# A change to a kernel

A Trainium2 kernel in raw Bass. Each change is traced through the code before it is run; then its result is given, and at the end why.

## The inputs

The reference program's inputs, by name, type and shape:

~~~text
x: float32 [4096, 64]
adj: int32 [4096, 4096]
L0_gnn_W: float32 [64, 64]
L0_gnn_a: float32 [128, 1]
L1_gnn_weight_w: float32 [64, 64]
L1_gnn_weight_a: float32 [128, 1]
L1_gnn_bias: float32 [64]
L2_gnn_W: float32 [64, 64]
L2_gnn_a: float32 [128, 1]
L3_gnn_W: float32 [64, 64]
L3_gnn_a: float32 [128, 1]
~~~

## The kernel

This version passes the check below. Parts that the changes do not touch are left out, as marked.

~~~python
from contextlib import ExitStack
import numpy as np
import concourse.bass as bass
from concourse import mybir
ALU = mybir.AluOpType
ACT = mybir.ActivationFunctionType
AX = mybir.AxisListType.X
F32 = mybir.dt.float32
F16 = mybir.dt.float16
BF16 = mybir.dt.bfloat16
I32 = mybir.dt.int32
P = 128
N = 4096
F = 64
TILES = N // P
LAYERS = 4
ALPHA = [0.2, 0.01, 0.2, 0.01]
ELU = [True, False, True, True]
BIAS_LAYER = 1
EPS = 1e-5
MASKED = -1e30
FLOOR = -1e20
BITS = 16
WORDS = N // BITS
WORDS_C = P // BITS
TCOL = F
SCOL = F + 1
WX = F + 2
UNIT = 64
UNITS = [24, 11, 9, 8, 7, 7, 6, 6] + [5] * 4 + [4] * 12 + [3] * 8
ROOM = [96] + [16] * 19 + [8] * 12
_UBASE = [sum(UNITS[:k]) for k in range(TILES + 1)]
OFFSET = [_UBASE[k] * UNIT % P for k in range(TILES)]
FIRST = [_UBASE[k] * UNIT // P for k in range(TILES + 1)]
CHUNKS = [-(-(OFFSET[k] + UNITS[k] * UNIT) // P) for k in range(TILES)]
PLACE = [sum(CHUNKS[:k]) for k in range(TILES + 1)]
NCH = FIRST[TILES]
assert _UBASE[TILES] * UNIT % P == 0
MAXC = max(CHUNKS)
MAXR = max(ROOM)
TILES_OF_CHUNK = [[k for k in range(TILES) if FIRST[k] <= c < FIRST[k] + CHUNKS[k]] for c in range(NCH)]
OWN = [sum(1 for t in TILES_OF_CHUNK if t[0] == k) for k in range(TILES)]
CENTER = N // 2
BATCHES = [(0, 1), (1, 3)] + [(k, 4) for k in range(4, TILES - 4, 4)] + [(TILES - 4, 2), (TILES - 2, 2)]
BMAX = 4
PART = 16
PART_ROOM = 24
LANES = max(ROOM) // PART
for _k, _n in BATCHES:
    assert len(set(ROOM[_k:_k + _n])) == 1 and OFFSET[_k] == 0
MAXB = max(n * ROOM[k] for k, n in BATCHES)
MAXBC = max(sum(CHUNKS[k:k + n]) for k, n in BATCHES)
CODE_BANKS = 3
GATHER_START = 3
GATHER_SHARE = 4
GROUP = 4
GROUPS = TILES // GROUP
SEG = 4
SEGS = []
for _k in range(TILES):
    for _c in range(0, CHUNKS[_k], SEG):
        SEGS.append((_k, _c, min(SEG, CHUNKS[_k] - _c)))
NSEG = len(SEGS)
SEG0 = [min(q for q in range(NSEG) if SEGS[q][0] == k) for k in range(TILES)]
SEGN = [sum(1 for s in SEGS if s[0] == k) for k in range(TILES)]
GROUP_END = [SEG0[g * GROUP + GROUP - 1] + SEGN[g * GROUP + GROUP - 1] for g in range(GROUPS)]
RING = 12
TRING = 8
LAG = {"spread": 0, "slope": 1, "mask": 2, "exp": 2, "turn": 3, "copy_turned": 4, "aggregate": 4,
       "combine": 5, "elu": 6, "center": 7, "rstd": 8, "scale": 10, "turn_x": 11, "copy_x": 12,
       "project": 14, "copy_wh": 15, "own": 15}
ROUNDS = TILES + max(LAG.values())
def tile_of(stage, i):
    k = i - LAG[stage]
    return k if 0 <= k < TILES else None
def segs(k):
    return () if k is None else range(SEG0[k], SEG0[k] + SEGN[k])
def group_of(stage, i):
    k = i - LAG[stage]
    return k // GROUP if 0 <= k < TILES and k % GROUP == GROUP - 1 else None
CONST_WIDTHS = [P, P, P, WORDS_C + 1, NCH, MAXR, BITS, TILES, 2 * TILES]
def pieces(b):
    k0, n = BATCHES[b]
    per = 512 // (ROOM[k0] + 1)
    total = FIRST[k0 + n] - FIRST[k0]
    return [(c, min(per, total - c)) for c in range(0, total, per)]
PIECE0 = [sum(len(pieces(j)) for j in range(b)) for b in range(len(BATCHES) + 1)]
def gat_kernel(nc, x_in, adj, adj_t, weights, bias, consts, out):
    with ExitStack() as ctx:
        def sb(name, shape, dt):
            return ctx.enter_context(nc.sbuf_tensor(name, shape, dt))
        def bank(name):
            return ctx.enter_context(nc.psum_tensor(name, [P, 512], F32))
        def sem(name):
            return ctx.enter_context(nc.semaphore(name))
        table = [nc.dram_tensor(f"table{l}", [N, WX], F32, kind="Internal").ap() for l in range(LAYERS)]
        packed = sb("packed", [P, sum(CONST_WIDTHS)], F32)
        ident, ones, before_f, packer_f, slot_col, room_row, bit_next, half_less, limits_row = [
            packed[:, sum(CONST_WIDTHS[:i]):sum(CONST_WIDTHS[:i + 1])] for i in range(len(CONST_WIDTHS))]
        limits = limits_row.rearrange("p (a k) -> p a k", a=2)
        before = sb("before", [P, P], BF16)
# ... lines 102 to 112 left out
        bias_sb = sb("bias_sb", [P, F], F32)
        x = sb("x", [P, TILES, F], F32)
        wh = sb("wh", [P, TILES, WX], F32)
        xt = sb("xt", [F, 2, GROUP * P], F32)
# ... lines 117 to 142 left out
        lonely = sb("lonely", [P, TILES], F32)
# ... lines 144 to 152 left out
        seg_sum = sb("seg_sum", [P, NSEG], F32)
        sloped_own = sb("sloped_own", [P, TILES], F32)
        row_max = sb("row_max", [P, TILES], F32)
        neg_max = sb("neg_max", [P, TILES], F32)
        den = sb("den", [P, GROUP], F32)
        num, res, low, elow = [key[:, i // 2, 2 * (i % 2):2 * (i % 2) + 2, :].rearrange(
            "p a (j f) -> p a j f", j=GROUP) for i in range(4)]
        lone_rows = arena[:, 3, 0:TILES * F].bitcast(F32).rearrange("p (k f) -> p k f", k=TILES)
        stats = sb("stats", [P, GROUP, 6], F32)
        mean_var = sb("mean_var", [P, 2, GROUP, 2], F32)
        stat = sb("stat", [P, 2, GROUP], F32)
        var = sb("var", [P, 2, GROUP], F32)
        rstd = sb("rstd", [P, 2, GROUP], F32)
# ... lines 166 to 172 left out
        agg_ps = banks[4:6]
        xt_ps = wh_ps = banks[7]
# ... lines 175 to 206 left out
        x_made = sem("x_made")
# ... lines 208 to 210 left out
        wh_copied = sem("wh_copied")
        written = sem("written")
# ... lines 213 to 216 left out
        slope_made = sem("slope_made")
# ... lines 218 to 223 left out
        aggregated = sem("aggregated")
        agg_read = sem("agg_read")
        den_made = sem("den_made")
        res_made = sem("res_made")
        low_made = sem("low_made")
        elow_made = sem("elow_made")
        var_made = sem("var_made")
        ln_made = sem("ln_made")
        rstd_made = sem("rstd_made")
        stored = sem("stored")
# ... lines 234 to 252 left out
        NLOAD = 4
        block = ctx.enter_context(nc.Block())
        tab_v = [t.rearrange("(p k) f -> p k f", p=P) for t in table]
        def tcol_wide(ap):
            return ap.broadcast_to([P, P])
        @block.sync
        def _(sp):
            sp.dma_start(wx[:, :, :], weights).then_inc(loaded, 16)
            sp.dma_start(packed[:, :], consts["packed"]).then_inc(loaded, 16)
            sp.dma_start(fix_f[:, :], consts["fix"]).then_inc(loaded, 16)
            sp.dma_start(bit_mask[:, :], consts["bit_mask"]).then_inc(loaded, 16)
            for k in range(TILES):
                if k >= 3:
                    sp.wait_ge(mask_made, k - 2)
                sp.dma_start(arena[:, k % 3, :], adj_t[k]).then_inc(adj_loaded[k % 3], 16)
                if k == 0:
                    sp.dma_start(x[:, :, :], x_in).then_inc(x_loaded, 16)
                    sp.dma_start(slot_row[:, :], consts["slot_row"]).then_inc(slots_loaded, 16)
                    sp.dma_start(bias_sb[:, :], bias.rearrange("(o f) -> o f", o=1).broadcast_to([P, F])).then_inc(
                        slots_loaded, 16)
            sp.wait_ge(flag_made, 1)
            over_flag = sp.value_load(flag[0:1, 0:1], min_val=0, max_val=1)
            with sp.If(over_flag == 0):
                for l in range(LAYERS):
                    for g in range(GROUPS):
                        if l < LAYERS - 1:
                            n = (l + 1) * GROUPS + g
                            sp.wait_ge(wh_copied, n + 1)
                            sp.dma_start(tab_v[l + 1][:, g * GROUP:(g + 1) * GROUP, :],
                                         wh[:, g * GROUP:(g + 1) * GROUP, :]).then_inc(written, 16)
                        else:
                            sp.wait_ge(x_made, l * GROUPS + g + 1)
                            sp.dma_start(out[:, g * GROUP:(g + 1) * GROUP, :],
                                         x[:, g * GROUP:(g + 1) * GROUP, :]).then_inc(stored, 16)
                sp.wait_ge(stored, 16 * GROUPS)
                sp.wait_ge(written, 16 * (1 + (LAYERS - 1) * GROUPS))
            with sp.Else():
                for l in range(LAYERS):
                    with sp.Fori(0, TILES) as k:
                        sp.wait_ge(d_x, l * TILES + k + 1)
                        sp.dma_start(arena[:, 0, :], adj[bass.ts(k, P), :]).then_inc(d_adj, 16)
                sp.wait_ge(d_x, LAYERS * TILES + 1)
                sp.dma_start(out, x[:, :, :]).then_inc(stored, 16)
                sp.wait_ge(stored, 16)
                sp.wait_ge(written, 16)
        @block.gpsimd
        def _(pool):
            def slot_rows(b):
                k0, n = BATCHES[b]
                if b >= 1:
                    pool.wait_ge(penalty_made, b)
                    pool.wait_ge(list_made, PIECE0[b])
                for k in range(k0, k0 + n):
                    at, w = (PLACE[k] - PLACE[k0]) * P, CHUNKS[k] * P
                    pool.wait_ge(signed, k + 1)
                    nc.gpsimd.tensor_tensor(inrow[:, at:at + w], begun[:, at:at + w], ended[:, at:at + w],
                                            ALU.subtract).then_inc(slots_made, 1)
            def columns(b):
                k0, n = BATCHES[b]
                places = n * ROOM[k0]
                wide = [P, places, BITS]
                pool.wait_ge(word_made, b + 1)
                nc.gpsimd.tensor_copy(word_f[:, 0:places], word[:, 0:places]).then_inc(word_turned, 1)
                pool.wait_ge(word_turned, b + 1)
                if b >= 1:
                    pool.wait_ge(col_used, b)
                nc.gpsimd.tensor_tensor(colv[:, 0:places * BITS].rearrange("p (r b) -> p r b", b=BITS),
                                        word_f[:, 0:places].unsqueeze(2).broadcast_to(wide),
                                        bit_next[:, :].unsqueeze(1).broadcast_to(wide), ALU.add).then_inc(col_made, 1)
            def gather(l, k, c):
                pool.indirect_dma_start(
                    out=xg[:, c, :], out_offset=None, in_=table[l][:, :],
                    in_offset=bass.IndirectOffsetOnAxis(ap=index[:, c:c + 1], axis=0),
                ).then_inc(gathered[k], 16)
            def gather_some(count, made):
                for c in range(started[0], min(started[0] + count, FIRST[BATCHES[made][0]] if made < len(BATCHES) else NCH)):
                    k = TILES_OF_CHUNK[c][0]
                    b = [b for b, (k0, n) in enumerate(BATCHES) if k0 <= k < k0 + n][0]
                    if started[0] == 0 or c == FIRST[BATCHES[b][0]]:
                        pool.wait_ge(index_made, b + 1)
                    gather(0, k, c)
                    started[0] += 1
            started = [0]
            pool.wait_ge(loaded, 16 * NLOAD)
            for b in range(len(BATCHES)):
                if b == GATHER_START:
                    pool.wait_ge(written, 16)
                if b >= 1:
                    slot_rows(b - 1)
# ... lines 342 to 346 left out
            gather_some(NCH, len(BATCHES))
            pool.wait_ge(flag_made, 1)
            over_flag = pool.value_load(flag[0:1, 0:1], min_val=0, max_val=1)
            with pool.If(over_flag == 0):
                for l in range(1, LAYERS):
                    pool.wait_ge(written, 16 * (1 + l * GROUPS))
                    for k in range(TILES):
                        if k % GROUP == 0:
                            pool.wait_ge(aggregated, (l - 1) * NSEG + GROUP_END[k // GROUP])
                        for c in range(FIRST[k] + CHUNKS[k] - OWN[k], FIRST[k] + CHUNKS[k]):
                            gather(l, k, c)
            with pool.Else():
                for k in range(TILES):
                    pool.wait_ge(gathered[k], 16 * OWN[k])
        @block.tensor
        def _(pe):
            def turn_rows(n, g, bank_free):
                if n >= 1:
                    pe.wait_ge(bank_free, n)
                for j in range(GROUP):
                    t = nc.tensor.transpose(xt_ps[0:F, j * P:(j + 1) * P], x[:, g * GROUP + j, :], ident[:, :])
                t.then_inc(xt_made, 1)
            def project_rows(n, l, dst=wh_ps):
                pe.wait_ge(xt_copied, n + 1)
                if n >= 1:
                    pe.wait_ge(wh_copied, n)
                for j in range(GROUP):
                    t = nc.tensor.matmul(dst[:, j * WX:(j + 1) * WX], xt[:, n % 2, j * P:(j + 1) * P],
                                         wx[:, l, :], start=True, stop=True)
                t.then_inc(wh_made, 1)
            def sum_rows(l):
                pe.wait_ge(xt_copied, (l + 1) * GROUPS)
                pe.wait_ge(wh_copied, (l + 1) * GROUPS)
                for g in range(GROUPS):
                    t = nc.tensor.matmul(wh_ps[:, 0:F], xsum[:, g:g + 1].broadcast_to([F, P]), wx[:, l, 0:F],
                                         start=(g == 0), stop=(g == GROUPS - 1))
                t.then_inc(sum_made, 1)
            pe.wait_ge(loaded, 16 * NLOAD)
            for l in range(LAYERS):
                if l >= 1:
                    pe.wait_ge(wx_copied, l)
                nc.tensor.transpose(xt_ps[0:F, 0:F], wx[:, l, 0:F], ident[0:F, 0:F]).then_inc(wt_done, 1)
                pe.wait_ge(wt_copied, l + 1)
                nc.tensor.matmul(wh_ps[0:F, 0:2], wt[:, :], wx[:, l, F:WX], start=True, stop=True).then_inc(wa_done, 1)
            pe.wait_ge(wx_copied, LAYERS)
            pe.wait_ge(cast_made, 1)
            def pack(k):
                pe.wait_ge(mask_made, k + 1)
                if k >= CODE_BANKS:
                    pe.wait_ge(codes_read, k - CODE_BANKS + 1)
                codes = codes_ps[k % CODE_BANKS]
                w = WORDS_C + 1
                nc.tensor.matmul(codes[:, 0:TILES * w], ones_b[0:3, :], fix[:, :], start=True, stop=False)
                for c in range(TILES):
                    t = nc.tensor.matmul(codes[:, c * w:(c + 1) * w], masks[:, k % 2, c * P:(c + 1) * P],
                                         packer[:, :], start=False, stop=(c == TILES - 1))
                t.then_inc(codes_made, 1)
            def first_slots(b):
                pe.wait_ge(deg_made, b + 1)
                nc.tensor.matmul(off_ps[:, 0:BATCHES[b][1]], before[:, :], degb[:, 0:BATCHES[b][1]],
                                 start=True, stop=True).then_inc(off_made, 1)
# ... lines 408 to 444 left out
            with pe.If(over_flag == 0):
                def spread(l, q):
# ... lines 447 to 450 left out
                    if n >= len(score_ps):
                        pe.wait_ge(masked, n - len(score_ps) + 1)
                    c1 = FIRST[k] + c0
                    at = (PLACE[k] + c0) * P
# ... lines 455 to 461 left out
                def turn(l, q):
                    k, c0, m = SEGS[q]
                    n = l * NSEG + q
                    pe.wait_ge(exped, n + 1)
                    if n >= 2:
                        pe.wait_ge(turned_copied, n - 1)
                    for c in range(m):
                        t = nc.tensor.transpose(turned_ps[n % 2][:, c * P:(c + 1) * P],
                                                score[:, n % RING, c * P:(c + 1) * P], ident[:, :])
                    t.then_inc(turned, 1)
                def aggregate(l, q):
                    k, c0, m = SEGS[q]
                    n = l * NSEG + q
                    ng = l * GROUPS + k // GROUP
                    if k % GROUP == 0 and c0 == 0 and ng >= 2:
                        pe.wait_ge(agg_read, ng - 1)
                    pe.wait_ge(turned_copied, n + 1)
                    for c in range(m):
                        t = nc.tensor.matmul(agg_ps[ng % 2][:, (k % GROUP) * F:(k % GROUP + 1) * F],
                                             slots_t[:, n % TRING, c * P:(c + 1) * P],
                                             xg[:, FIRST[k] + c0 + c, 0:F],
                                             start=(c0 + c == 0), stop=(c0 + c == CHUNKS[k] - 1))
                    t.then_inc(aggregated, 1)
                for l in range(LAYERS):
                    if l >= 1:
                        sum_rows(l)
                    for i in range(ROUNDS):
# ... lines 489 to 496 left out
                        if g is not None and l < LAYERS - 1:
                            pe.wait_ge(x_made, l * GROUPS + g + 1)
                            if g == 0:
                                pe.wait_ge(sum_copied, l + 1)
# ... lines 501 to 503 left out
            with pe.Else():
                for l in range(LAYERS):
                    if l > 0:
                        pe.wait_ge(d_x, l * TILES + 1)
                        for g in range(GROUPS):
                            turn_rows(l * GROUPS + g, g, wh_copied)
                            project_rows(l * GROUPS + g, l)
                    pe.wait_ge(wh_copied, (l + 1) * GROUPS)
                    for k in range(TILES):
                        n = l * TILES + k
                        if n >= 2:
                            pe.wait_ge(d_trow_copied, n - 1)
                        nc.tensor.transpose(banks[2 + n % 2][:, 0:P], tcol_wide(wh[:, k, TCOL:TCOL + 1]),
                                            ident[:, :]).then_inc(d_trow, 1)
                    with pe.Fori(0, TILES) as k:
                        pe.wait_ge(d_exp, l * TILES + k + 1)
# ... lines 520 to 530 left out
                            if c4 == TILES // 4 - 1:
                                t.then_inc(d_agg, 1)
        @block.scalar
        def _(sc):
            def copy_wh(n, g, src=wh_ps):
                sc.wait_ge(wh_made, n + 1)
                nc.scalar.copy(wh[:, g * GROUP:(g + 1) * GROUP, :],
                               src[:, 0:GROUP * WX].rearrange("p (j f) -> p j f", j=GROUP)).then_inc(wh_copied, 1)
            def copy_xt(n):
                sc.wait_ge(xt_made, n + 1)
                if n >= 2:
                    sc.wait_ge(wh_made, n - 1)
                nc.scalar.activation(xt[:, n % 2, :], xt_ps[0:F, :], ACT.Copy,
                                     accum_out=xsum[:, n % GROUPS:n % GROUPS + 1]).then_inc(xt_copied, 1)
            def estimate_rstd(h, n, scale, asked, logged, answered, count):
                sc.wait_ge(asked, count)
                nc.scalar.activation(rstd[:, h, 0:n], var[:, h, 0:n], ACT.Ln, scale=scale).then_inc(logged, 1)
                sc.wait_ge(logged, count)
                nc.scalar.activation(rstd[:, h, 0:n], rstd[:, h, 0:n], ACT.Exp, scale=-0.5).then_inc(answered, 1)
            nc.scalar.preload_act_table_set("natural_log_exp_and_others")
            for l in range(LAYERS):
                sc.wait_ge(wt_done, l + 1)
                if l >= 1:
                    sc.wait_ge(wa_done, l)
                nc.scalar.copy(wt[:, :], xt_ps[0:F, 0:F]).then_inc(wt_copied, 1)
            def make_mask(k):
                sc.wait_ge(adj_loaded[k % 3], 16 * (k // 3 + 1))
                if k >= 2:
                    sc.wait_ge(codes_made, k - 1)
                nc.scalar.activation(masks[:, k % 2, :], arena[:, k % 3, :], ACT.Sign, bias=half[:, :]).then_inc(mask_made, 1)
# ... lines 561 to 573 left out
            for b in range(len(BATCHES) + 1):
                if b < len(BATCHES):
                    k0, n = BATCHES[b]
                    for k in range(k0, k0 + n):
# ... lines 578 to 582 left out
                        if k == GROUPS + 1:
                            sc.wait_ge(wh_copied, GROUPS)
                            sc.dma_start(tab_v[0], wh[:, :, :]).then_inc(written, 16)
                if b >= 1:
                    slot_signs(b - 1)
            sc.wait_ge(flag_made, 1)
            over_flag = sc.value_load(flag[0:1, 0:1], min_val=0, max_val=1)
            with sc.If(over_flag == 0):
                def slope(l, q):
                    k, c0, m = SEGS[q]
                    n = l * NSEG + q
                    sc.wait_ge(score_made, n + 1)
                    if n >= RING:
                        sc.wait_ge(turned, n - RING + 1)
                    if k % GROUP == 0 and c0 == 0:
                        sc.wait_ge(slope_made, l * GROUPS + k // GROUP + 1)
                    nc.scalar.activation(score[:, n % RING, 0:m * P], score_ps[n % len(score_ps)][:, 0:m * P], ACT.Relu,
                                         bias=sloped_own[:, k:k + 1], scale=ALPHA[l] - 1.0).then_inc(sloped, 1)
                def exponentials(l, q):
                    k, c0, m = SEGS[q]
                    n = l * NSEG + q
                    sc.wait_ge(max_made, l * TILES + k + 1)
                    s = score[:, n % RING, 0:m * P]
                    nc.scalar.activation(s, s, ACT.Exp, bias=neg_max[:, k:k + 1],
                                         accum_out=seg_sum[:, q:q + 1]).then_inc(exped, 1)
                def copy_turned(l, q):
                    k, c0, m = SEGS[q]
                    n = l * NSEG + q
                    sc.wait_ge(turned, n + 1)
                    if n >= TRING:
                        sc.wait_ge(aggregated, n - TRING + 1)
                    nc.scalar.copy(slots_t[:, n % TRING, 0:m * P], turned_ps[n % 2][:, 0:m * P]).then_inc(turned_copied, 1)
                def elu_part(l, g):
                    sc.wait_ge(agg_read, l * GROUPS + g + 1)
                    nc.scalar.activation(elow[:, g % 2, :, :], num[:, g % 2, :, :], ACT.Exp).then_inc(elow_made, 1)
                for l in range(LAYERS):
                    for i in range(ROUNDS):
                        for q in segs(tile_of("copy_turned", i)):
                            copy_turned(l, q)
                        g = group_of("copy_wh", i)
                        if g is not None and l < LAYERS - 1:
                            copy_wh((l + 1) * GROUPS + g, g)
                        g = group_of("copy_x", i)
                        if g is not None and l < LAYERS - 1:
                            copy_xt((l + 1) * GROUPS + g)
                        for q in segs(tile_of("slope", i)):
                            slope(l, q)
                        g = group_of("rstd", i)
                        if g is not None:
                            estimate_rstd(g % 2, GROUP, -2.0, var_made, ln_made, rstd_made, l * GROUPS + g + 1)
                        g = group_of("elu", i)
                        if g is not None and ELU[l]:
                            elu_part(l, g)
                        for q in segs(tile_of("exp", i)):
                            exponentials(l, q)
            with sc.Else():
                e = 0
                for l in range(LAYERS):
# ... lines 641 to 651 left out
                    with sc.Fori(0, TILES) as k:
                        sc.wait_ge(d_x, l * TILES + k + 1)
                        nc.scalar.activation(z, arena[:, 3, :].bitcast(F32), ACT.Identity,
                                             bias=sloped_own[:, bass.ds(k, 1)], scale=ALPHA[l]).then_inc(d_z, 1)
                        sc.wait_ge(d_max, l * TILES + k + 1)
                        nc.scalar.activation(z, arena[:, 1, :].bitcast(F32), ACT.Exp, bias=neg_max[:, 0:1],
                                             accum_out=seg_sum[:, 0:1]).then_inc(d_exp, 1)
                        for c4 in range(TILES // 4):
                            sc.wait_ge(d_turned, (l * TILES + k) * (TILES // 4) + c4 + 1)
                            nc.scalar.copy(dense_t[:, :], turned_ps[0][:, :]).then_inc(d_turned_copied, 1)
                        sc.wait_ge(d_low, l * TILES + k + 1)
                        nc.scalar.activation(elow[:, 0, 0, :], low[:, 0, 0, :], ACT.Exp).then_inc(d_elow, 1)
                        estimate_rstd(0, 1, 1.0, d_var, d_ln, d_rstd, l * TILES + k + 1)
        @block.vector
        def _(v):
            steps = [0]
            def link(ins):
                steps[0] += 1
                ins.then_inc(dve, 1)
                v.wait_ge(dve, steps[0])
            def copy_wh(n, g):
                v.wait_ge(wh_made, n + 1)
                nc.vector.tensor_copy(wh[:, g * GROUP:(g + 1) * GROUP, :],
                                      wh_ps[:, 0:GROUP * WX].rearrange("p (j f) -> p j f", j=GROUP)).then_inc(wh_copied, 1)
            nc.vector.memset(half[:, :], -0.5)
            v.wait_ge(loaded, 16 * NLOAD)
            for dst, src in [(packer, packer_f), (fix, fix_f), (ones_b, ones), (before, before_f), (ident_b, ident)]:
                t = nc.vector.tensor_copy(dst[:, :], src[:, :])
            t.then_inc(cast_made, 1)
            for l in range(LAYERS):
                v.wait_ge(wa_done, l + 1)
                nc.vector.tensor_copy(wx[:, l, TCOL:TCOL + 1], wh_ps[0:F, 1:2])
                nc.vector.tensor_copy(wx[:, l, SCOL:SCOL + 1], wh_ps[0:F, 0:1]).then_inc(wx_copied, 1)
            lane = [(dve, 0)] * max(BMAX, LANES)
            counts = {}
            def ready(j=None):
                for at in set(lane if j is None else [lane[j]]):
                    if at[1] > 0:
                        v.wait_ge(*at)
            def done(ins, j=None, signal=None):
                signal = signal or dve
                if signal is dve:
                    steps[0] += 1
                    count = steps[0]
                else:
                    count = counts[signal] = counts.get(signal, 0) + 1
                ins.then_inc(signal, 1)
                for t in range(len(lane)) if j is None else [j]:
                    lane[t] = (signal, count)
            def first_round(k, j, room):
                v.wait_ge(codes_made, k + 1)
                both = codes_ps[k % CODE_BANKS][:, 0:TILES * (WORDS_C + 1)].rearrange("p (c w) -> p c w", w=WORDS_C + 1)
                words = both[:, :, 0:WORDS_C]
                found = top[:, j * room:j * room + 8]
                done(nc.vector.max(out=found, in_=words), j)
                done(nc.vector.tensor_reduce(deg[:, k:k + 1], both[:, :, WORDS_C], AX, ALU.add), j,
                     codes_read if room == 8 else None)
                if room > 8:
                    ready(j)
                    done(nc.vector.match_replace(out=key[:, 0, j, :].rearrange("p (c w) -> p c w", w=WORDS_C),
                                                 in_to_replace=found, in_values=words, imm_value=0.0), j, codes_read)
# ... lines 713 to 808 left out
            nc.vector.tensor_reduce(over_sum[:, :], over[:, :, :].rearrange("p a b -> p (a b)"), AX,
                                    ALU.add).then_inc(over_made, 1)
            v.wait_ge(over_summed, 1)
            nc.vector.tensor_scalar(flag[0:1, 0:1], off_ps[0:1, 0:1], 0.0, None, ALU.is_gt).then_inc(flag_made, 1)
            v.wait_ge(flag_made, 1)
            over_flag = v.value_load(flag[0:1, 0:1], min_val=0, max_val=1)
            def center(link, h, n, asked):
                wide = [P, n, F]
                y, st, sq = res[:, h, 0:n, :], stat[:, h, 0:n], num[:, h, 0:n, :]
                link(nc.vector.tensor_reduce(st, y, AX, ALU.add))
                link(nc.vector.tensor_scalar(st, st, -1.0 / F, None, ALU.mult))
                link(nc.vector.tensor_tensor(y, y, st.unsqueeze(2).broadcast_to(wide), ALU.add))
                link(nc.vector.tensor_tensor(sq, y, y, ALU.mult))
                link(nc.vector.tensor_reduce(st, sq, AX, ALU.add))
                nc.vector.tensor_scalar(var[:, h, 0:n], st, 1.0 / F, EPS, ALU.mult, ALU.add).then_inc(asked, 1)
            def scale_rows(link, h, n, xs, answered, count, last):
                y, st, r, va = res[:, h, 0:n, :], stat[:, h, 0:n], rstd[:, h, 0:n], var[:, h, 0:n]
                v.wait_ge(answered, count)
                link(nc.vector.tensor_tensor(st, r, r, ALU.mult))
                link(nc.vector.tensor_tensor(st, st, va, ALU.mult))
                link(nc.vector.tensor_scalar(st, st, -0.5, 1.5, ALU.mult, ALU.add))
                link(nc.vector.tensor_tensor(st, st, r, ALU.mult))
                last(nc.vector.tensor_tensor(xs, y, st.unsqueeze(2).broadcast_to([P, n, F]), ALU.mult))
            with v.If(over_flag == 0):
                def slope(l, g):
                    k = g * GROUP
                    nc.vector.tensor_scalar(sloped_own[:, k:k + GROUP], wh[:, k:k + GROUP, SCOL], ALPHA[l] - 1.0, None,
                                            ALU.mult).then_inc(slope_made, 1)
                def mask_scores(l, k):
                    for q in segs(k):
                        _, c0, m = SEGS[q]
                        n = l * NSEG + q
                        y = score[:, n % RING, 0:m * P]
                        v.wait_ge(sloped, n + 1)
                        nc.vector.tensor_tensor_reduce(out=y, in0=score_ps[n % len(score_ps)][:, 0:m * P], in1=y, scale=1.0,
                                                       scalar=MASKED, op0=ALU.add, op1=ALU.max,
                                                       accum_out=seg_max[:, q:q + 1]).then_inc(masked, 1)
                    q = SEG0[k]
                    v.wait_ge(masked, l * NSEG + q + SEGN[k])
                    rm = seg_max[:, q:q + 1]
                    if SEGN[k] > 1:
                        rm = row_max[:, k:k + 1]
                        link(nc.vector.tensor_reduce(rm, seg_max[:, q:q + SEGN[k]], AX, ALU.max))
                    nc.vector.tensor_scalar(neg_max[:, k:k + 1], rm, FLOOR, -1.0, ALU.max, ALU.mult).then_inc(max_made, 1)
                def combine(l, g):
                    k0, h = g * GROUP, g % 2
                    y = num[:, h, :, :]
                    v.wait_ge(aggregated, l * NSEG + GROUP_END[g])
                    several = max(SEGN[k0:k0 + GROUP]) > 1
                    if several:
                        for j in range(GROUP):
                            q, n = SEG0[k0 + j], SEGN[k0 + j]
                            t = nc.vector.tensor_reduce(den[:, j:j + 1], seg_sum[:, q:q + n], AX, ALU.add)
                        link(t)
                    src = den[:, :] if several else seg_sum[:, SEG0[k0]:SEG0[k0] + GROUP]
                    link(nc.vector.tensor_tensor(den[:, :], src, lonely[:, k0:k0 + GROUP], ALU.add))
                    link(nc.vector.reciprocal(den[:, :], den[:, :]))
                    for j in range(GROUP):
                        t = nc.vector.scalar_tensor_tensor(
                            out=y[:, j, :], in0=agg_ps[(l * GROUPS + g) % 2][:, j * F:(j + 1) * F],
                            scalar=den[:, j:j + 1], in1=lone_rows[:, k0 + j, :], op0=ALU.mult, op1=ALU.add)
                    t.then_inc(agg_read, 1)
                    v.wait_ge(agg_read, l * GROUPS + g + 1)
                    xs = x[:, k0:k0 + GROUP, :]
                    if l == BIAS_LAYER:
                        link(nc.vector.tensor_tensor(y, y, bias_sb[:, :].unsqueeze(1).broadcast_to([P, GROUP, F]), ALU.add))
                    if ELU[l]:
                        nc.vector.scalar_tensor_tensor(out=res[:, h, :, :], in0=y, scalar=0.0, in1=xs,
                                                       op0=ALU.max, op1=ALU.add).then_inc(res_made, 1)
                    else:
                        nc.vector.tensor_tensor(res[:, h, :, :], y, xs, ALU.add).then_inc(res_made, 1)
                def norm_stats(l, g):
                    h = g % 2
                    y = res[:, h, :, :]
                    v.wait_ge(res_made, l * GROUPS + g + 1)
                    if ELU[l]:
                        v.wait_ge(elow_made, sum(ELU[:l]) * GROUPS + g + 1)
                        link(nc.vector.scalar_tensor_tensor(out=y, in0=elow[:, h, :, :], scalar=1.0, in1=y,
                                                            op0=ALU.min, op1=ALU.add))
                    for j in range(GROUP):
                        t = nc.vector.bn_stats(out=stats[:, j, :], in_=y[:, j, :])
                    link(t)
                    for j in range(GROUP):
                        t = nc.vector.bn_aggr(out=mean_var[:, h, j, :], in_=stats[:, j, :])
                    link(t)
                    nc.vector.tensor_scalar(var[:, h, :], mean_var[:, h, :, 1], -0.5, -0.5 * EPS, ALU.mult,
                                            ALU.add).then_inc(var_made, 1)
                    nc.vector.tensor_tensor(y, y, mean_var[:, h, :, 0].unsqueeze(2).broadcast_to([P, GROUP, F]),
                                            ALU.subtract).then_inc(centered, 1)
                def norm_rows(l, g):
                    h = g % 2
                    st, r = stat[:, h, :], rstd[:, h, :]
                    v.wait_ge(rstd_made, l * GROUPS + g + 1)
                    link(nc.vector.tensor_tensor(st, r, r, ALU.mult))
                    link(nc.vector.tensor_tensor(st, st, var[:, h, :], ALU.mult))
                    link(nc.vector.scalar_tensor_tensor(out=st, in0=st, scalar=1.5, in1=r, op0=ALU.add, op1=ALU.mult))
                    v.wait_ge(centered, l * GROUPS + g + 1)
                    nc.vector.tensor_tensor(x[:, g * GROUP:(g + 1) * GROUP, :], res[:, h, :, :],
                                            st.unsqueeze(2).broadcast_to([P, GROUP, F]), ALU.mult).then_inc(x_made, 1)
                for l in range(LAYERS):
                    for i in range(ROUNDS):
                        if l == 0 and i == 0:
                            v.wait_ge(wh_copied, GROUPS)
                            for g in range(GROUPS):
                                slope(0, g)
                        if i == 0:
                            v.wait_ge(sum_made, l + 1)
                            nc.vector.tensor_scalar(sum_wh[:, :], wh_ps[:, 0:F], 1.0 / N, None,
                                                    ALU.mult).then_inc(sum_copied, 1)
                            v.wait_ge(sum_copied, l + 1)
                            link(nc.vector.tensor_tensor(lone_rows[:, :, :],
# ... lines 920 to 934 left out
                        if g is not None and l < LAYERS - 1:
                            v.wait_ge(wh_copied, (l + 1) * GROUPS + g + 1)
                            slope(l + 1, g)
            with v.Else():
                nc.vector.memset(stat[:, 0, 0:1], 0.0).then_inc(d_x, 1)
                v.wait_ge(d_x, 1)
                for l in range(LAYERS):
# ... lines 942 to 952 left out
                        def dlink(ins):
                            n[0] += 1
                            ins.then_inc(d_dve, 1)
                            v.wait_ge(d_dve, (l * TILES + k) * per + n[0])
# ... lines 957 to 980 left out
                        def last(ins):
                            ins.then_inc(d_x, 1)
                            v.wait_ge(d_x, l * TILES + k + 2)
# ... lines 984 to 998 left out
    def rows(a):
        return np.broadcast_to(np.asarray(a), (P, len(a)))
# ... lines 1001 to 1009 left out
def kernel(x, adj, L0_gnn_W, L0_gnn_a, L1_gnn_weight_w, L1_gnn_weight_a, L1_gnn_bias,
# ... lines 1011 to 1025 left out
    for name, a in feeds.items():
        a = _np.ascontiguousarray(a)
        arrays[f"in_{name}"] = a
        aps[name] = nc.dram_tensor(f"in_{name}", a.shape, _mybir.dt.from_np(a.dtype), kind="ExternalInput").ap()
    out = nc.dram_tensor("out_x", (P, TILES, F), _mybir.dt.float32, kind="ExternalOutput").ap()
# ... lines 1031 to 1035 left out
~~~

## The check

Each version is built for the chip and then run in the instruction-level simulator with its race detector on. The run must end, and the outputs must be finite and agree with the reference within bounds. A version can fail by a data race, a semaphore race, a deadlock, NaN or inf, wrong values, a read of memory that it has not written, or a refusal by the build. The simulator fills memory that was never written with NaN and refuses most reads of bytes that still belong to an earlier tile.

## Change 1, to the kernel above

~~~diff
--- before.py
+++ after.py
@@ -54,7 +54,9 @@
 GATHER_START = 3
 GATHER_SHARE = 4
 GROUP = 4
-GROUPS = TILES // GROUP
+START = list(range(0, TILES - GROUP + 1, GROUP)) + [TILES - 2, TILES]
+GROUPS = len(START) - 1
+GROUP_OF = [max(g for g in range(GROUPS) if START[g] <= k) for k in range(TILES)]
 SEG = 4
 SEGS = []
 for _k in range(TILES):
@@ -63,21 +65,23 @@
 NSEG = len(SEGS)
 SEG0 = [min(q for q in range(NSEG) if SEGS[q][0] == k) for k in range(TILES)]
 SEGN = [sum(1 for s in SEGS if s[0] == k) for k in range(TILES)]
-GROUP_END = [SEG0[g * GROUP + GROUP - 1] + SEGN[g * GROUP + GROUP - 1] for g in range(GROUPS)]
+GROUP_END = [SEG0[START[g + 1] - 1] + SEGN[START[g + 1] - 1] for g in range(GROUPS)]
 RING = 12
 TRING = 8
 LAG = {"spread": 0, "slope": 1, "mask": 2, "exp": 2, "turn": 3, "copy_turned": 4, "aggregate": 4,
        "combine": 5, "elu": 6, "center": 7, "rstd": 8, "scale": 10, "turn_x": 11, "copy_x": 12,
        "project": 14, "copy_wh": 15, "own": 15}
-ROUNDS = TILES + max(LAG.values())
+ROUNDS = GROUPS * GROUP + max(LAG.values())
 def tile_of(stage, i):
     k = i - LAG[stage]
     return k if 0 <= k < TILES else None
 def segs(k):
     return () if k is None else range(SEG0[k], SEG0[k] + SEGN[k])
 def group_of(stage, i):
-    k = i - LAG[stage]
-    return k // GROUP if 0 <= k < TILES and k % GROUP == GROUP - 1 else None
+    for g in range(GROUPS):
+        if i == (g + 1) * GROUP - 1 + LAG[stage]:
+            return g
+    return None
 CONST_WIDTHS = [P, P, P, WORDS_C + 1, NCH, MAXR, BITS, TILES, 2 * TILES]
 def pieces(b):
     k0, n = BATCHES[b]
@@ -278,12 +282,12 @@
                         if l < LAYERS - 1:
                             n = (l + 1) * GROUPS + g
                             sp.wait_ge(wh_copied, n + 1)
-                            sp.dma_start(tab_v[l + 1][:, g * GROUP:(g + 1) * GROUP, :],
-                                         wh[:, g * GROUP:(g + 1) * GROUP, :]).then_inc(written, 16)
+                            sp.dma_start(tab_v[l + 1][:, START[g]:START[g + 1], :],
+                                         wh[:, START[g]:START[g + 1], :]).then_inc(written, 16)
                         else:
                             sp.wait_ge(x_made, l * GROUPS + g + 1)
-                            sp.dma_start(out[:, g * GROUP:(g + 1) * GROUP, :],
-                                         x[:, g * GROUP:(g + 1) * GROUP, :]).then_inc(stored, 16)
+                            sp.dma_start(out[:, START[g]:START[g + 1], :],
+                                         x[:, START[g]:START[g + 1], :]).then_inc(stored, 16)
                 sp.wait_ge(stored, 16 * GROUPS)
                 sp.wait_ge(written, 16 * (1 + (LAYERS - 1) * GROUPS))
             with sp.Else():
@@ -351,8 +355,8 @@
                 for l in range(1, LAYERS):
                     pool.wait_ge(written, 16 * (1 + l * GROUPS))
                     for k in range(TILES):
-                        if k % GROUP == 0:
-                            pool.wait_ge(aggregated, (l - 1) * NSEG + GROUP_END[k // GROUP])
+                        if k in START:
+                            pool.wait_ge(aggregated, (l - 1) * NSEG + GROUP_END[GROUP_OF[k]])
                         for c in range(FIRST[k] + CHUNKS[k] - OWN[k], FIRST[k] + CHUNKS[k]):
                             gather(l, k, c)
             with pool.Else():
@@ -363,14 +367,15 @@
             def turn_rows(n, g, bank_free):
                 if n >= 1:
                     pe.wait_ge(bank_free, n)
-                for j in range(GROUP):
-                    t = nc.tensor.transpose(xt_ps[0:F, j * P:(j + 1) * P], x[:, g * GROUP + j, :], ident[:, :])
+                for j in range(START[g + 1] - START[g]):
+                    t = nc.tensor.transpose(xt_ps[0:F, j * P:(j + 1) * P], x[:, START[g] + j, :], ident[:, :])
                 t.then_inc(xt_made, 1)
             def project_rows(n, l, dst=wh_ps):
                 pe.wait_ge(xt_copied, n + 1)
                 if n >= 1:
                     pe.wait_ge(wh_copied, n)
-                for j in range(GROUP):
+                g = n % GROUPS
+                for j in range(START[g + 1] - START[g]):
                     t = nc.tensor.matmul(dst[:, j * WX:(j + 1) * WX], xt[:, n % 2, j * P:(j + 1) * P],
                                          wx[:, l, :], start=True, stop=True)
                 t.then_inc(wh_made, 1)
@@ -472,12 +477,13 @@
                 def aggregate(l, q):
                     k, c0, m = SEGS[q]
                     n = l * NSEG + q
-                    ng = l * GROUPS + k // GROUP
-                    if k % GROUP == 0 and c0 == 0 and ng >= 2:
+                    ng = l * GROUPS + GROUP_OF[k]
+                    j = k - START[GROUP_OF[k]]
+                    if k in START and c0 == 0 and ng >= 2:
                         pe.wait_ge(agg_read, ng - 1)
                     pe.wait_ge(turned_copied, n + 1)
                     for c in range(m):
-                        t = nc.tensor.matmul(agg_ps[ng % 2][:, (k % GROUP) * F:(k % GROUP + 1) * F],
+                        t = nc.tensor.matmul(agg_ps[ng % 2][:, j * F:(j + 1) * F],
                                              slots_t[:, n % TRING, c * P:(c + 1) * P],
                                              xg[:, FIRST[k] + c0 + c, 0:F],
                                              start=(c0 + c == 0), stop=(c0 + c == CHUNKS[k] - 1))
@@ -534,13 +540,14 @@
         def _(sc):
             def copy_wh(n, g, src=wh_ps):
                 sc.wait_ge(wh_made, n + 1)
-                nc.scalar.copy(wh[:, g * GROUP:(g + 1) * GROUP, :],
-                               src[:, 0:GROUP * WX].rearrange("p (j f) -> p j f", j=GROUP)).then_inc(wh_copied, 1)
+                nc.scalar.copy(wh[:, START[g]:START[g + 1], :],
+                               src[:, 0:(START[g + 1] - START[g]) * WX].rearrange("p (j f) -> p j f", f=WX)).then_inc(wh_copied, 1)
             def copy_xt(n):
                 sc.wait_ge(xt_made, n + 1)
                 if n >= 2:
                     sc.wait_ge(wh_made, n - 1)
-                nc.scalar.activation(xt[:, n % 2, :], xt_ps[0:F, :], ACT.Copy,
+                w = (START[n % GROUPS + 1] - START[n % GROUPS]) * P
+                nc.scalar.activation(xt[:, n % 2, 0:w], xt_ps[0:F, 0:w], ACT.Copy,
                                      accum_out=xsum[:, n % GROUPS:n % GROUPS + 1]).then_inc(xt_copied, 1)
             def estimate_rstd(h, n, scale, asked, logged, answered, count):
                 sc.wait_ge(asked, count)
@@ -594,8 +601,8 @@
                     sc.wait_ge(score_made, n + 1)
                     if n >= RING:
                         sc.wait_ge(turned, n - RING + 1)
-                    if k % GROUP == 0 and c0 == 0:
-                        sc.wait_ge(slope_made, l * GROUPS + k // GROUP + 1)
+                    if k in START and c0 == 0:
+                        sc.wait_ge(slope_made, l * GROUPS + GROUP_OF[k] + 1)
                     nc.scalar.activation(score[:, n % RING, 0:m * P], score_ps[n % len(score_ps)][:, 0:m * P], ACT.Relu,
                                          bias=sloped_own[:, k:k + 1], scale=ALPHA[l] - 1.0).then_inc(sloped, 1)
                 def exponentials(l, q):
@@ -614,7 +621,8 @@
                     nc.scalar.copy(slots_t[:, n % TRING, 0:m * P], turned_ps[n % 2][:, 0:m * P]).then_inc(turned_copied, 1)
                 def elu_part(l, g):
                     sc.wait_ge(agg_read, l * GROUPS + g + 1)
-                    nc.scalar.activation(elow[:, g % 2, :, :], num[:, g % 2, :, :], ACT.Exp).then_inc(elow_made, 1)
+                    nc.scalar.activation(elow[:, g % 2, 0:START[g + 1] - START[g], :],
+                                         num[:, g % 2, 0:START[g + 1] - START[g], :], ACT.Exp).then_inc(elow_made, 1)
                 for l in range(LAYERS):
                     for i in range(ROUNDS):
                         for q in segs(tile_of("copy_turned", i)):
@@ -629,7 +637,7 @@
                             slope(l, q)
                         g = group_of("rstd", i)
                         if g is not None:
-                            estimate_rstd(g % 2, GROUP, -2.0, var_made, ln_made, rstd_made, l * GROUPS + g + 1)
+                            estimate_rstd(g % 2, START[g + 1] - START[g], -2.0, var_made, ln_made, rstd_made, l * GROUPS + g + 1)
                         g = group_of("elu", i)
                         if g is not None and ELU[l]:
                             elu_part(l, g)
@@ -671,8 +679,8 @@
                 v.wait_ge(dve, steps[0])
             def copy_wh(n, g):
                 v.wait_ge(wh_made, n + 1)
-                nc.vector.tensor_copy(wh[:, g * GROUP:(g + 1) * GROUP, :],
-                                      wh_ps[:, 0:GROUP * WX].rearrange("p (j f) -> p j f", j=GROUP)).then_inc(wh_copied, 1)
+                nc.vector.tensor_copy(wh[:, START[g]:START[g + 1], :],
+                                      wh_ps[:, 0:(START[g + 1] - START[g]) * WX].rearrange("p (j f) -> p j f", f=WX)).then_inc(wh_copied, 1)
             nc.vector.memset(half[:, :], -0.5)
             v.wait_ge(loaded, 16 * NLOAD)
             for dst, src in [(packer, packer_f), (fix, fix_f), (ones_b, ones), (before, before_f), (ident_b, ident)]:
@@ -831,8 +839,8 @@
                 last(nc.vector.tensor_tensor(xs, y, st.unsqueeze(2).broadcast_to([P, n, F]), ALU.mult))
             with v.If(over_flag == 0):
                 def slope(l, g):
-                    k = g * GROUP
-                    nc.vector.tensor_scalar(sloped_own[:, k:k + GROUP], wh[:, k:k + GROUP, SCOL], ALPHA[l] - 1.0, None,
+                    k, k1 = START[g:g + 2]
+                    nc.vector.tensor_scalar(sloped_own[:, k:k1], wh[:, k:k1, SCOL], ALPHA[l] - 1.0, None,
                                             ALU.mult).then_inc(slope_made, 1)
                 def mask_scores(l, k):
                     for q in segs(k):
@@ -851,60 +859,64 @@
                         link(nc.vector.tensor_reduce(rm, seg_max[:, q:q + SEGN[k]], AX, ALU.max))
                     nc.vector.tensor_scalar(neg_max[:, k:k + 1], rm, FLOOR, -1.0, ALU.max, ALU.mult).then_inc(max_made, 1)
                 def combine(l, g):
-                    k0, h = g * GROUP, g % 2
-                    y = num[:, h, :, :]
+                    k0, k1, h = START[g], START[g + 1], g % 2
+                    m = k1 - k0
+                    y, rs = num[:, h, 0:m, :], res[:, h, 0:m, :]
                     v.wait_ge(aggregated, l * NSEG + GROUP_END[g])
-                    several = max(SEGN[k0:k0 + GROUP]) > 1
+                    several = max(SEGN[k0:k1]) > 1
                     if several:
-                        for j in range(GROUP):
+                        for j in range(m):
                             q, n = SEG0[k0 + j], SEGN[k0 + j]
                             t = nc.vector.tensor_reduce(den[:, j:j + 1], seg_sum[:, q:q + n], AX, ALU.add)
                         link(t)
-                    src = den[:, :] if several else seg_sum[:, SEG0[k0]:SEG0[k0] + GROUP]
-                    link(nc.vector.tensor_tensor(den[:, :], src, lonely[:, k0:k0 + GROUP], ALU.add))
-                    link(nc.vector.reciprocal(den[:, :], den[:, :]))
-                    for j in range(GROUP):
+                    dn = den[:, 0:m]
+                    src = dn if several else seg_sum[:, SEG0[k0]:SEG0[k0] + m]
+                    link(nc.vector.tensor_tensor(dn, src, lonely[:, k0:k1], ALU.add))
+                    link(nc.vector.reciprocal(dn, dn))
+                    for j in range(m):
                         t = nc.vector.scalar_tensor_tensor(
                             out=y[:, j, :], in0=agg_ps[(l * GROUPS + g) % 2][:, j * F:(j + 1) * F],
                             scalar=den[:, j:j + 1], in1=lone_rows[:, k0 + j, :], op0=ALU.mult, op1=ALU.add)
                     t.then_inc(agg_read, 1)
                     v.wait_ge(agg_read, l * GROUPS + g + 1)
-                    xs = x[:, k0:k0 + GROUP, :]
+                    xs = x[:, k0:k1, :]
                     if l == BIAS_LAYER:
-                        link(nc.vector.tensor_tensor(y, y, bias_sb[:, :].unsqueeze(1).broadcast_to([P, GROUP, F]), ALU.add))
+                        link(nc.vector.tensor_tensor(y, y, bias_sb[:, :].unsqueeze(1).broadcast_to([P, m, F]), ALU.add))
                     if ELU[l]:
-                        nc.vector.scalar_tensor_tensor(out=res[:, h, :, :], in0=y, scalar=0.0, in1=xs,
+                        nc.vector.scalar_tensor_tensor(out=rs, in0=y, scalar=0.0, in1=xs,
                                                        op0=ALU.max, op1=ALU.add).then_inc(res_made, 1)
                     else:
-                        nc.vector.tensor_tensor(res[:, h, :, :], y, xs, ALU.add).then_inc(res_made, 1)
+                        nc.vector.tensor_tensor(rs, y, xs, ALU.add).then_inc(res_made, 1)
                 def norm_stats(l, g):
                     h = g % 2
-                    y = res[:, h, :, :]
+                    m = START[g + 1] - START[g]
+                    y = res[:, h, 0:m, :]
                     v.wait_ge(res_made, l * GROUPS + g + 1)
                     if ELU[l]:
                         v.wait_ge(elow_made, sum(ELU[:l]) * GROUPS + g + 1)
-                        link(nc.vector.scalar_tensor_tensor(out=y, in0=elow[:, h, :, :], scalar=1.0, in1=y,
+                        link(nc.vector.scalar_tensor_tensor(out=y, in0=elow[:, h, 0:m, :], scalar=1.0, in1=y,
                                                             op0=ALU.min, op1=ALU.add))
-                    for j in range(GROUP):
+                    for j in range(m):
                         t = nc.vector.bn_stats(out=stats[:, j, :], in_=y[:, j, :])
                     link(t)
-                    for j in range(GROUP):
+                    for j in range(m):
                         t = nc.vector.bn_aggr(out=mean_var[:, h, j, :], in_=stats[:, j, :])
                     link(t)
-                    nc.vector.tensor_scalar(var[:, h, :], mean_var[:, h, :, 1], -0.5, -0.5 * EPS, ALU.mult,
+                    nc.vector.tensor_scalar(var[:, h, 0:m], mean_var[:, h, 0:m, 1], -0.5, -0.5 * EPS, ALU.mult,
                                             ALU.add).then_inc(var_made, 1)
-                    nc.vector.tensor_tensor(y, y, mean_var[:, h, :, 0].unsqueeze(2).broadcast_to([P, GROUP, F]),
+                    nc.vector.tensor_tensor(y, y, mean_var[:, h, 0:m, 0].unsqueeze(2).broadcast_to([P, m, F]),
                                             ALU.subtract).then_inc(centered, 1)
                 def norm_rows(l, g):
                     h = g % 2
-                    st, r = stat[:, h, :], rstd[:, h, :]
+                    m = START[g + 1] - START[g]
+                    st, r = stat[:, h, 0:m], rstd[:, h, 0:m]
                     v.wait_ge(rstd_made, l * GROUPS + g + 1)
                     link(nc.vector.tensor_tensor(st, r, r, ALU.mult))
-                    link(nc.vector.tensor_tensor(st, st, var[:, h, :], ALU.mult))
+                    link(nc.vector.tensor_tensor(st, st, var[:, h, 0:m], ALU.mult))
                     link(nc.vector.scalar_tensor_tensor(out=st, in0=st, scalar=1.5, in1=r, op0=ALU.add, op1=ALU.mult))
                     v.wait_ge(centered, l * GROUPS + g + 1)
-                    nc.vector.tensor_tensor(x[:, g * GROUP:(g + 1) * GROUP, :], res[:, h, :, :],
-                                            st.unsqueeze(2).broadcast_to([P, GROUP, F]), ALU.mult).then_inc(x_made, 1)
+                    nc.vector.tensor_tensor(x[:, START[g]:START[g + 1], :], res[:, h, 0:m, :],
+                                            st.unsqueeze(2).broadcast_to([P, m, F]), ALU.mult).then_inc(x_made, 1)
                 for l in range(LAYERS):
                     for i in range(ROUNDS):
                         if l == 0 and i == 0:
~~~

### Trace

1. Inventory, in diff order.
 - Constants: `START`, `GROUPS`, `GROUP_OF`, `GROUP_END`, `ROUNDS`, `group_of`.
 - sync: DMA slices of `wh`, `x`, `tab_v`, `out`; counts on `written`, `stored`.
 - gpsimd: when to wait on `aggregated` before regathering `xg`.
 - tensor: `turn_rows` and `project_rows` (bank 7, `xt`), `aggregate` (`agg_ps`, `agg_read`).
 - scalar: `copy_wh`, `copy_xt` (`xt`, `xsum`), `slope` wait, `elu_part`, `estimate_rstd` widths.
 - vector: `copy_wh`, `slope`, `combine`, `norm_stats`, `norm_rows` cut to m tiles of `num`, `res`, `den`, `var`, `rstd`, `stat`, `x`.
 - Unedited text that uses `GROUPS`: the scalar DMA of `tab_v[0]`, `sum_rows`, the Else branches, final waits.

2. Constants. `range(0, 29, 4)` gives 0, 4, ..., 28; appending 30 and 32 makes ten entries. `GROUPS` is 9: groups 0 to 6 hold four tiles, group 7 holds 28 and 29, group 8 holds 30 and 31. `ROUNDS` is 36 + 15 = 51, so i reaches 50. `group_of("own", i)` for g = 8 needs i = 35 + 15 = 50, the last round, so no group is dropped. `tile_of` still stops at tile 31.

3. Is each group combined only after its tiles? Group 7 is combined at i = 31 + 5 = 36; tile 29 is aggregated at i = 33. Group 8 is combined at 40; tile 31 is aggregated at 35. `combine` also waits `aggregated` for `GROUP_END[g]`, built from tile `START[g + 1] - 1`: tiles 29 and 31. Correct.

4. Regathering. `UNITS` sums to 146 before tile 24, then adds 3 per tile: tile 28 begins at unit 158, tile 30 at 164. A chunk is two units, so both starts have `OFFSET` 0. Does a chunk cross the new boundary at 30? Tile 29 covers units 161 to 163, chunks 80 and 81; tile 30 begins chunk 82. None crosses. In layer 1 at k = 28, gpsimd waits for `aggregated` through tile 29, which covers shared chunk 80. At k = 30 it waits through tile 31.

5. Aggregation banks. `ng = l * 9 + GROUP_OF[k]` is used by both writer and reader, so the odd group count makes no disagreement. Tile 30 in layer 0 has ng = 8, j = 0, bank 0, and waits `agg_read` 7, meaning group 6 (also bank 0) was read. Next layer group 0 has ng = 9, bank 1, and waits `agg_read` 8, meaning group 7, the last user of bank 1, was read. Columns of group 7 are 0 to 127 on both sides. Tile k finishes its matmuls before k + 1 starts, and the Trainium skill's PSUM page says `first_mm` clears bits, not data, so finished sums survive.

6. Can the tensor queue block there for ever? Tile 30 aggregates in tensor round 34 and needs vector `combine(l, 6)` in vector round 32. That needs tile 27, aggregated in tensor round 31, while vector round 32 masks tile 30, spread in round 30. Every dependency points to an earlier round. No cycle.

7. Halves `h = g % 2`. Group 8 of one layer and group 0 of the next now both have h = 0, a new adjacency. Does group 0 overwrite live data?
 - `combine(l+1, 0)` comes in round 8 of the next layer, after `norm_rows(l, 8)` in round 45 on the same vector queue, with several `link` waits between.
 - `elu_part(l, 8)` reads `num[:, 0]`, and `norm_stats(l, 8)` waited `elow_made` for it before going on.
 - scalar writes `rstd[:, 0]` for the next layer only after `var_made`, which the vector queue raises after its old reads of `rstd`.
 - scalar writes `elow[:, 0]` again only after `agg_read` of the new group, later than its old read.
 The halves are safe despite the adjacency.

8. `elow_made` target: layer 2 has `sum(ELU[:2])` = 1, so group 0 waits 9 + 1 = 10; layer 0 made nine and layer 1 none. Consistent. `var_made`, `rstd_made`, `centered`, `x_made` each rise once per group, and their targets use `l * GROUPS + g + 1`.

9. Transposes and projection. For n = 16, g = 7, w = 2 * 128 = 256. `turn_rows` writes xt_ps columns 0 to 255, `copy_xt` reads exactly these and sums them into `xsum` column 7; `project_rows` reads j = 0 and 1. n = 17 does the same in column 8. No stale columns enter a sum, so the nine columns in `sum_rows` add all 4096 rows once. `xt` half n % 2 is global; `copy_xt(n)` waits `wh_made` n - 1, which releases n - 2. The `xsum` allocation is left out; a width given by `GROUPS` would follow, and no printed line shows otherwise.

10. `copy_wh` for g = 8 reads 132 columns, splits with f = 66 into two rows and writes `wh[:, 30:32]`. Shapes agree. All operands keep engine and memory; only counts shrink. ScalarE and VectorE reading fp32 PSUM remains legal.

11. Own scores. `slope(l+1, g)` writes tiles `START[g]` to `START[g+1]` and raises `slope_made`. Scalar at tile 30 waits l * 9 + 9, at tile 28 l * 9 + 8. All nine are raised, since layer 0 loops `range(GROUPS)` and later layers finish at round 50. Overwriting `sloped_own` follows `wh_copied`, which scalar raises after its earlier slopes.

12. DMA counts. `written` becomes 16 * (1 + 9l) for each layer; sync issues nine per layer. `wait_ge(written, 16 * (1 + l * GROUPS))` is the full total at that point, so no partial completions can stand in. The Trainium skill's DMA page warns about partial counts of DMAs sharing a semaphore; a full total avoids that. The last layer stores nine pieces and waits 144.

13. Prologue. Scalar now issues the `tab_v[0]` DMA at k = 10, not 9, after `wh_copied` 9. Gpsimd waits `written` at b = 3, before `slot_rows(2)`. Is there a cycle? Batch 3 covers k = 8 to 11, so both positions lie inside it, before `slot_signs(2)`. `make_mask(10)` needs `codes_made` 9, hence `pack(8)`, which needs `codes_read` 6, from vector batch 2. Group 8's turn and projection fall in left-out lines, as does whether vector needs batch 2's slots first. The printed lines show no cycle.

14. Else branch: the printed loops call `turn_rows` and `project_rows` over `range(GROUPS)` with matching counts. Division by m is absent; `stats` and `mean_var` are written for j < m and read only there, so no unwritten bytes enter.

15. Weighing. No fault follows from printed lines. The riskiest new access is the reuse of half 0 by group 0 right after group 8, closed by the `link` waits between on the vector queue, together with `v.wait_ge(elow_made, ...)` and `v.wait_ge(rstd_made, ...)` for the scalar reads. The residual risk is the ninth group in the unseen prologue, where a deadlock would be the first form. The forecast is a pass.

Verdict before the run: it passes the check (chance of passing: 86 in 100).

### Result

The version passed the check.

## Why change 1 passed

A near version deadlocked:

~~~text
DeadlockException: Deadlock detected!
simulate(): machine quiescent with 13 timeline(s) still parked — deadlock:
  Core 0: PE waits for ACT, ACT waits for PE.
  The program has branches, so an instruction said to be still to come may never run.
  Core 0: PE is stuck at I-3494 (Matmult, kernel.py:372): wh_copied (Sem138) is 15 and must be >= 16. ACT I-6820 (TensorCopy, kernel.py:544) would add 1, but comes 4 instructions after I-6813, where ACT is stuck; 47 more instructions would add to it.
[cut]
~~~

From that version to this one:

~~~diff
--- before.py
+++ after.py
@@ -72,6 +72,5 @@
        "combine": 5, "elu": 6, "center": 7, "rstd": 8, "scale": 10, "turn_x": 11, "copy_x": 12,
        "project": 14, "copy_wh": 15, "own": 15}
-SHORT = START[-2] - START[-3]
-ROUNDS = TILES + max(LAG.values()) + GROUP - SHORT
+ROUNDS = GROUPS * GROUP + max(LAG.values())
 def tile_of(stage, i):
     k = i - LAG[stage]
@@ -81,5 +80,5 @@
 def group_of(stage, i):
     for g in range(GROUPS):
-        if i == START[g + 1] - 1 + LAG[stage] + (GROUP - SHORT if g == GROUPS - 1 else 0):
+        if i == (g + 1) * GROUP - 1 + LAG[stage]:
             return g
     return None
~~~

The weak spot is the spacing between groups in the round pipeline. Turn and projection share a bank, `xt_ps = wh_ps = banks[7]`, and `turn_rows` waits `bank_free` to reach n before it transposes group n. `LAG` puts `"turn_x"` at 11 and `"project"` at 14, so consecutive groups must lie at least three rounds apart; at exactly three, the order of the two calls within a round decides, and those lines are left out.

`if i == (g + 1) * GROUP - 1 + LAG[stage]` keeps them four apart, even for the two-tile groups. Group 6 is projected in round 27 + 14 = 41 and group 7 is turned in 31 + 11 = 42.

The near version used `START[g + 1] - 1 + LAG[stage]` for every group but the last. Group 7 was turned in round 29 + 11 = 40, ahead of group 6's projection in round 41 on the same in-order tensor queue. The message shows that wait: PE stuck with `wh_copied` 15, needing 16. For the rows of layer 1, n = 9 + 7 = 16, and the missing increment is the copy of group 6, whose projection stands behind the stuck transpose. ACT waits for PE in turn; its own wait is cut from the message. The fast path's `turn_rows` call is left out, so that it passes `wh_copied` rests on the message. The rule comes from the code and the message.

On a chip. No chip run of this version is shown, and a pass in the simulator leaves that open.

The trace in hindsight. The forecast was right, but the risk that the near version exposes was never tested. Step 6 tests rounds for deadlock only around `aggregate` and `agg_read`. Step 9 follows columns and the `xt` halves, not the `wh_copied` wait before bank 7 is reused, and not turn 11 against project 14. Step 2 checks only that the last group is not dropped. Step 6 also says that every dependency points to an earlier round, which is false: `aggregate` waits for `copy_turned`, and both have lag 4, so that wait is met within the same round. The other steps hold on recount. Step 15 names the reuse of half 0 as riskiest, while the group spacing was the place that broke nearby. Steps 9, 13 and 15 left doubts on left-out lines: the width of `xsum` and the ninth group in the prologue. The pass settles both for the simulator.

To carry over. When a software pipeline's groups become shorter, compare the rounds between consecutive groups with the lag between two stages that share a buffer on one in-order queue. If group g + 1's early stage comes before group g's late stage and waits for its result, the queue blocks itself.
